# A change to a kernel

A Trainium2 kernel in raw Bass. Each change is traced through the code before it is run; then its result is given, and at the end why.

## The inputs

The reference program's inputs, by name, type and shape:

~~~text
x: float32 [3125, 256]
src: int32 [50000]
dst: int32 [50000]
edge_attr_2: float32 [50000, 2]
L0_gnn_W_forward: float32 [64, 256]
L0_gnn_W_reverse: float32 [64, 256]
L0_gnn_attn_forward: float32 [1, 4, 64]
L0_mix_Wq: float32 [4, 256, 256]
L0_mix_Wk: float32 [4, 256, 256]
L0_mix_Wv: float32 [4, 256, 256]
L0_mix_Wo: float32 [4, 256, 256]
L0_mix_bo: float32 [4, 256]
L0_mix_ln1_g: float32 [4, 256]
L0_mix_ln1_b: float32 [4, 256]
L0_mix_W1: float32 [4, 256, 1024]
L0_mix_b1: float32 [4, 1024]
L0_mix_W2: float32 [4, 1024, 256]
L0_mix_b2: float32 [4, 256]
L0_mix_ln2_g: float32 [4, 256]
L0_mix_ln2_b: float32 [4, 256]
L0_ffn_gate_w: float32 [256, 8]
L0_ffn_gate_b: float32 [8]
L0_ffn_W1: float32 [8, 256, 512]
L0_ffn_b1: float32 [8, 512]
L0_ffn_W2: float32 [8, 512, 256]
L0_ffn_b2: float32 [8, 256]
L1_gnn_weight: float32 [512, 256]
L1_gnn_bias: float32 [256]
L1_mix_w_qkv: float32 [256, 768]
L1_mix_b_qkv: float32 [768]
L1_mix_kln_g: float32 [32]
L1_mix_kln_b: float32 [32]
L1_mix_vln_g: float32 [32]
L1_mix_vln_b: float32 [32]
L1_mix_w1: float32 [256, 256]
L1_mix_b1: float32 [256]
L1_mix_w2: float32 [256, 256]
L1_mix_b2: float32 [256]
L1_ffn_Wr: float32 [256, 8]
L1_ffn_br: float32 [8]
L1_ffn_W1: float32 [8, 256, 256]
L1_ffn_b1: float32 [8, 256]
L1_ffn_g1: float32 [8, 256]
L1_ffn_be1: float32 [8, 256]
L1_ffn_m1: float32 [8, 256]
L1_ffn_v1: float32 [8, 256]
L1_ffn_W2: float32 [8, 256, 256]
L1_ffn_b2: float32 [8, 256]
L1_ffn_g2: float32 [8, 256]
L1_ffn_be2: float32 [8, 256]
L1_ffn_m2: float32 [8, 256]
L1_ffn_v2: float32 [8, 256]
L1_ffn_Wo: float32 [8, 256, 256]
L1_ffn_bo: float32 [8, 256]
~~~

## The kernel

This version passes the check below. Parts that the changes do not touch are left out, as marked.

~~~python
from contextlib import ExitStack, contextmanager
import concourse.bass as bass
from concourse import mybir
F32 = mybir.dt.float32
R32 = mybir.dt.float32r
I32 = mybir.dt.int32
ALU = mybir.AluOpType
ACT = mybir.ActivationFunctionType
AX = mybir.AxisListType
P = 128
D = 256
H = D // P
N = 3125
TP = 125
NT = N // TP
GT = 5
NG = NT // GT
TS = TP + 1
E = 50000
CH = 128
NCH = 400
RW = 100
RR = NCH // RW
CG = 10
NCG = NCH // CG
GC = CG // 2
PR = CG // 2
NPR = NCH // 2
W = 48
WS = 128
NW = 25
NP = NW * WS
MH = 4
# ... lines 34 to 39 left out
    def __call__(self, instruction, by=1):
# ... lines 41 to 62 left out
NL = 4
# ... lines 64 to 78 left out
UG = RR
UB = 2
# ... lines 81 to 87 left out
NUN = 32
UT = 2 * P
F_RET = F_MOE + NUN * MT
# ... lines 91 to 97 left out
NGR = (E + UG * CH - 1) // (UG * CH)
NGP = 60
NGA = NGR - NGP
W_KV = NGA - 2 * NG
NB_LOW = 2
LOW = NB_LOW * GT * TP
HALVES = (tuple(range(NB_LOW, NG)), tuple(range(NB_LOW)))
# ... lines 105 to 108 left out
NMA = 2 * NE * len(HALVES[0])
W_FIRST = [m for m, (e, g, u) in enumerate(UNIT_LIST) if g == UNIT_LIST[0 if m < NMA else NMA][1] and u == 0]
Y_TAB = Y_EXP + 2 * NUN
# ... lines 112 to 118 left out
def build(nc, ctx, a, out):
    def sem(name):
        return ctx.enter_context(nc.semaphore(name))
    def sb(name, shape, dt=F32, scope=ctx):
        return scope.enter_context(nc.sbuf_tensor(name, shape, dt))
# ... lines 124 to 126 left out
    table1 = dram("table1", (N, 2 * D))
    table2 = dram("table2", (N, D))
    yslots = dram("yslots", (NUN * UT, D))
    spill = dram("spill", (NCG, P, CG * MW))
    ident = sb("ident", [P, P])
    blocks = sb("blocks", [P, P])
# ... lines 133 to 136 left out
    srcT = sb("srcT", [P, NCH + 2 * CG], I32)
    relT = sb("relT", [P, NCH + UC])
    restT = sb("restT", [P, NCH])
    base_i = sb("base_i", [1, NPR], I32)
# ... lines 141 to 189 left out
    pg = ctx.enter_context(nc.psum_tensor("pg", [P, 1, 512], F32))
# ... lines 191 to 193 left out
    gat = sb("gat", [P, 2, GC, TW], F32, sg)
    m1 = sb("m1", [P, GC, MW], F32, sg)
    m2 = sb("m2", [P, 2, GC, MW], F32, sg)
# ... lines 197 to 311 left out
    b1u = sb("b1u", [P, NUN, MT], F32, s6m)
    tabi = sb("tabi", [P, 2 * NUN], I32, s6m)
    uei = sb("uei", [1, NUN], I32, s6m)
# ... lines 315 to 324 left out
    ue = sb("ue", [P, NUN], F32, s6m)
# ... lines 326 to 331 left out
    oha = sb("oha", [TP, 2, 2, GT, 2 * NUN], F32, s6m)
# ... lines 333 to 356 left out
    x_rows = sb("x_rows", [P, UB, UG, 2 * D], R32, s78)
    idx1 = sb("idx1", [P, UC], I32, s78)
    oh1 = sb("oh1", [P, UB, UG, TP], R32, s78)
# ... lines 360 to 364 left out
    rw = [sb(f"rw{k}", [P, H, D], R32, s7) for k in range(2)]
# ... lines 366 to 411 left out
    t_bank, a_bank, b_bank = pt[:, 0], pt[:, 1], pg[:, 0]
    def weights_of(m):
        e, g, u = UNIT_LIST[m]
        return e if m < NMA else NE + e
    def first_of(m):
        return 0 if m < NMA else NMA
    def last_of(m):
        return NMA - 1 if m < NMA else NM - 1
# ... lines 420 to 430 left out
    for m in range(2 * NG):
        if m == 0:
            R_A[m], F = F, F + 2
        if m + 1 < 2 * NG:
            R_A[m + 1], F = F, F + 2
        R_B[m], F = F, F + 2
    def y_head(h):
        return Y_AGG + h + (Y_ADDS[NMA] if h >= NTA else 0)
    def y_unit(m):
        return Y_AGG + (NTA if m < NMA else NT) + Y_ADDS[m]
    def d_done(m):
        return F_FFN1 + 4 + 4 * (m + 1)
    def first_tiles(m):
        return range(SUB[m % 2][1] - 1)
    def last_tile(m):
        return (SUB[m % 2][1] - 1,)
    def edge_group(n):
        return NGP + n if n < NGA else n - NGA
# ... lines 449 to 457 stand in the diff
    C_BIAS = [C_SOFT[0] + 1 + 3 * len(HALVES[0])]
    C_SOFT.append(C_BIAS[0] + len(HALVES[1]) + 1)
    C_BIAS.append(C_SOFT[1] + 1 + 3 * len(HALVES[1]))
    T_BIAS = [0, 1 + 3 * len(HALVES[0])]
    bias_items = [[(k, i) for k in range(len(half)) for i in range(3)] for half in HALVES]
    unit_banks = [[pa[:, i] for i in range(3)], [pt[:, i] for i in range(2)]]
    kv_banks = [pg[:, 0], pb[:, 1]]
    ret_banks = [pg[:, 0], pt[:, 0]]
    s_banks, v_bank = [pb[:, 0], pt[:, 0]], pt[:, 1]
    def win_bank(n):
        return (kv_banks if n < W_KV else ret_banks)[n % 2]
    s = {}
    for n in ("stage x_ld edge_ld w_ld const pool_w dve_w dve_go act_go pe_go "
              "mvr sdr hn_ready t_ps t_hi t_lo y_ps y_used row_st "
              "settle_DVE settle_PE settle_Pool settle_SP settle_Activation gat0 gat1 msg_ready msg_st0 msg_st1 "
              "msg_ld0 msg_ld1 msg_one oh_ready wm_ready ax_ready win_ps win_used "
              "g_ps g_used out_st "
              "up_ps gf_done f_hi f_lo act_used "
              "sm_ld bo_ld b2_ready wq_ld wvo_ld w1_ld w2_ld wq_hi wq_lo bq_go bq_ps bq_ev w1_hi w1_lo b1_ps b1_ready w1b w2_hi w2_lo "
              "n_st n_rs n_ap n_T n_hi n_lo h_st h_rs h_ap h_T h_hi h_lo q_sm q_T q_hi q_lo m_ps m_add "
              "kp_ps k_ev qp_ps q_ev kmax km_T km_red km_d km_go bc_ps k_sub k_corr k_exp q_sub q_exp "
              "t_acc cs_up tn_go tn_T ta_go cx_ps cx_go mo_ps mo_hi mo_lo d_ps d_add "
              "xin_ld p6_ld lg_go ex_go cw_go e_ready "
              "t1_st0 t1_st1 t1_st2 t1_st3 t1_st4 z_ready p7_ld kv_go sq_go kv_ready pe7 dve7 g7 "
              "ra_ld ra_used ra_oh ra_mm ra_w rb_ld rb_in rb_oh rb_mm rb_w rb_sum "
              "cwt cwg_in row_go rw0 rw1 rw2 rw3 rw4 o1_ready "
              "p9_ld f_ld0 f_ld1 f_split bn_go act9").split():
        s[n] = sem(n)
    past = {}
    for new, old, value in (("e_ld0", "wq_ld", 128), ("e_ld1", "bo_ld", 128), ("e_ld2", "wvo_ld", 128), ("e_ld3", "sm_ld", 320),
                            ("row2_st0", "row_st", 32 * NG + 16), ("row2_st1", "x_ld", 32), ("x_ld1", "p7_ld", 0), ("x_ld2", "p9_ld", 0),
                            ("x_ld3", "f_ld0", 0), ("x_ld4", "f_ld1", 0), ("be6_ld", "w_ld", 48),
                            ("tab_go", "tn_go", NL), ("acc1_0", "ta_go", NL), ("xg_ld0", "gat0", 16 * GC * NCG), ("xg_ld1", "gat1", 16 * GC * NCG),
                            ("xg_T", "n_T", 3 * NG * NL), ("xg_up", "n_hi", 3 * NG * NL),
                            ("yo_go", "m_add", 3 * NG * NL), ("uw_ld0", "msg_st0", 16 * NCG), ("uw_ld1", "msg_st1", 16 * NCG), ("uw_ld2", "msg_ld0", 8 * NCG), ("yo_st0", "w1_ld", 48), ("yo_st1", "w2_ld", 64),
                            ("cg_ld0", "rw0", 0), ("cg_ld1", "rw1", 0), ("cg_ld2", "rw2", 0), ("cg_ld3", "rw3", 0),
                            ("cg_used", "d_add", GT * NL * NG), ("tr_hi", "q_hi", 3 * NG * NL)):
        s[new], past[new] = s[old], value
    block = ctx.enter_context(nc.Block())
    xg = a["x"].rearrange("(g t p) d -> g p t d", g=NG, p=TP)
    og = out.rearrange("(g t p) d -> g p t d", g=NG, p=TP)
    def x_loaded(g):
        return s[f"x_ld{g}"] if g else s["x_ld"]
    def by_rows(dst, src_):
        for rows in (slice(0, 112), slice(112, TP)):
            yield dst[rows], src_[rows]
    def stage_end(eng, n):
        eng.drain().then_inc(s["stage"], 1)
        eng.wait_ge(s["stage"], 5 * n)
    def settle(eng):
        eng.sem_inc(s["settle_" + eng.engine.name], 1)
    def slot_free(t, j):
        return t + (2, 0, 1, 1, 1)[j]
    def hi_lo_products(ps, lhs, rhs, first=True, last=True):
        for n, (l, r) in enumerate(((0, 0), (0, 1), (1, 0))):
# ... lines 513 to 521 left out
    def expert_of(values, u):
        return bass.ds(values[u], 1)
    def unit_experts(engine):
        return [v for i in range(0, NUN, 8) for v in nc.values_load_multi_w_load_instructions(
            uei[0:1, i:i + 8], engines=[engine], min_val=0, max_val=NE - 1,
            skip_runtime_bounds_check_because="stage 6 makes it with a minimum of NE - 1 from sums of comparisons")[1]]
# ... lines 528 to 535 left out
    y_banks = [[pa[:, 0], pa[:, 1]], [pa[:, 2], pg[:, 0]]]
# ... lines 537 to 558 left out
    def _(sp):
# ... lines 560 to 569 left out
        def edge_rows(to, flat, first, n, at=0, size=row, k=1):
            sp.dma_start(to[first:first + n, at * k:(at + size) * k],
                         flat[(first * row + at) * k:((first + n - 1) * row + at + size) * k].rearrange("(p e) -> p e", p=n)
                         ).then_inc(s["edge_ld"], 16)
        def pad_rows(to, flat, k=1):
# ... lines 575 to 607 left out
        for n, name in enumerate(("ln1", "ln2")):
# ... lines 609 to 627 left out
        def store_message(i):
            sp.wait_ge(s["msg_ready"], i + 1)
            sp.dma_start(spill[i // 2][:, i % 2 * GC * MW:(i % 2 + 1) * GC * MW],
# ... lines 631 to 637 left out
        for k, (l, g) in enumerate(slots):
# ... lines 639 to 651 left out
        for b in range(2):
            sp.wait_ge(s[f"msg_st{b}"], 16 * NCG)
# ... lines 654 to 656 left out
        for to, of in by_rows(xin[:, :, :], a["x"].rearrange("(t p) d -> p t d", p=TP)):
            sp.dma_start(to, of).then_inc(s["xin_ld"], 16)
        with sp.Fori(1, NCG // 2) as i:
            for b in range(2):
                sp.wait_ge(s["win_ps"], (i * 2 + b - 1) * PR)
                sp.dma_start(msg[:, b].rearrange("p c f -> p (c f)"),
                             spill[bass.ds(i * 2 + b, 1)].rearrange("o p c -> p (o c)")).then_inc(s[f"msg_ld{b}"], 16)
        with sp.If(rest_flag(sp) == 1):
            sp.wait_ge(s["win_ps"], NPR)
            with sp.Fori(0, NCG) as n:
                sp.wait_ge(s["ra_used"], n + 1)
                sp.dma_start(msg[:, 0].rearrange("p c f -> p (c f)"),
                             spill[bass.ds(n, 1)].rearrange("o p c -> p (o c)")).then_inc(s["ra_ld"], 16)
# ... lines 670 to 687 left out
        for n in range(2):
            for k, name in enumerate(("g", "be", "m", "v", "b")):
# ... lines 690 to 692 left out
        sp.wait_ge(s["tab_go"], past["tab_go"] + 1)
# ... lines 694 to 701 left out
        for u in range(NUN):
            for i in range(2):
                sp.wait_ge(s["yo_go"], past["yo_go"] + 2 * u + i + 1)
                sp.dma_start(yslots[(2 * u + i) * P:(2 * u + i + 1) * P, :], yo[:, i, :]).then_inc(s[f"yo_st{i}"], 16)
            if u + 3 < NUN:
                up_weights(u + 3)
            if u == 0:
# ... lines 709 to 713 left out
                for n, part in enumerate("gb"):
# ... lines 715 to 725 left out
        for t in range(NT):
            sp.wait_ge(s["y_used"], 3 + Y_TAB + t + 1)
            for to, of in by_rows(table1[t * TP:(t + 1) * TP], trow1[:, t % GT, :, :].rearrange("p k d -> p (k d)").bitcast(F32)):
# ... lines 729 to 731 left out
        def expert_loads(w):
            if w:
                sp.wait_ge(s["f_split"], w)
            for k, name in enumerate(("W1", "W2", "Wo")):
# ... lines 736 to 756 left out
    def _(pool):
# ... lines 758 to 761 left out
        me(nc.gpsimd.memset(blocks[:, :], 1.0))
# ... lines 763 to 769 left out
        bl = blocks[:, :].rearrange("p (b e) -> p b e", e=32)
# ... lines 771 to 785 left out
        def fetch(i):
            if i >= 2:
                pool.wait_ge(s["msg_ready"], i - 1)
            if i >= 1:
                pool.wait_ge(s[f"gat{(i - 1) % 2}"], 16 * GC * ((i - 1) // 2 + 1))
            for c in range(GC):
                pool.indirect_dma_start(out=gat[:, i % 2, c, :], out_offset=None, in_=table0,
                                        in_offset=bass.IndirectOffsetOnAxis(ap=srcT[:, i * GC + c:i * GC + c + 1], axis=0)
# ... lines 794 to 811 left out
        def fetch_next(i):
            if i + 2 < 2 * NCG:
# ... lines 814 to 850 left out
        def weigh_hots(n):
# ... lines 852 to 854 left out
            for at in (slice(0, 4), slice(4, CG)):
                cols = slice(n * CG + at.start, n * CG + at.stop)
                k = at.stop - at.start
                nc.gpsimd.tensor_tensor(ohx[:, n % 2, at, 0:MH - 1, :], ohx[:, n % 2, at, MH:MH + 1, :].to_broadcast([P, k, MH - 1, W]),
                                        ex[:, cols, 0:MH - 1].unsqueeze(3).to_broadcast([P, k, MH - 1, W]),
                                        ALU.mult).then_inc(s["wm_ready"], 1)
        for n in range(NCG):
# ... lines 862 to 881 left out
        for b in range(2):
            pool.wait_ge(s[f"row2_st{b}"], past[f"row2_st{b}"] + 32 * len(range(b, NG, 2)))
        pool.wait_ge(s["tab_go"], past["tab_go"] + 2)
        for u in range(NUN):
            if u >= 2:
                pool.wait_ge(s["xg_T"], past["xg_T"] + u - 1)
            for i in range(2):
                pool.indirect_dma_start(out=xtok[:, u % 2 * 2 + i, :], out_offset=None, in_=table2,
                                        in_offset=bass.IndirectOffsetOnAxis(ap=tabi[:, 2 * u + i:2 * u + i + 1], axis=0)
# ... lines 891 to 894 left out
        for i in range(2):
            pool.wait_ge(s[f"yo_st{i}"], past[f"yo_st{i}"] + 16 * NUN)
        for t in range(NT):
            if t >= 4:
                pool.wait_ge(s["cg_used"], past["cg_used"] + t - 3)
            for k in range(2):
                pool.indirect_dma_start(out=cg_rows(t, k), out_offset=None, in_=yslots,
                                        in_offset=bass.IndirectOffsetOnAxis(ap=si[:, k * NT + t:k * NT + t + 1], axis=0)
                                        ).then_inc(s[f"cg_ld{t % 4}"], 16)
        with pool.If(rest_flag(pool) == 1):
            for j in range(GT):
                pool.wait_ge(s[f"t1_st{j}"], 32 * NG)
            with pool.Fori(0, NU) as n:
                pool.wait_ge(s["rb_in"], n + 1)
                settle(pool)
                for c in range(UC):
                    pool.indirect_dma_start(out=x_rows[:, 0, c, :].bitcast(F32), out_offset=None, in_=table1,
                                            in_offset=bass.IndirectOffsetOnAxis(ap=idx1[:, c:c + 1], axis=0)
                                            ).then_inc(s["rb_ld"], 16)
            pool.wait_ge(s["rb_sum"], 1)
        def fetch_groups(groups):
# ... lines 916 to 922 stand in the diff
                                            ).then_inc(s[f"rw{n % UB}"], 16)
        def out_root(h):
            t = TILES[h]
            pool.wait_ge(s["sq_go"], 2 * NT + h + 1)
            nc.gpsimd.tensor_tensor(ssr[:, t:t + 1], ss[:, t:t + 1], w_half[:, :], ALU.pow).then_inc(s["row_go"], 1)
        def row_root(h):
            t = TILES[h]
            pool.wait_ge(s["mvr"], Q_FFN1 + h + 1)
            me.link(pool, nc.gpsimd.tensor_tensor(w_rs[:, t:t + 1], w_ve[:, t:t + 1], w_half[:, :], ALU.pow))
            nc.gpsimd.tensor_tensor(w_nr[:, t:t + 1], w_nm[:, t:t + 1], w_rs[:, t:t + 1], ALU.mult).then_inc(s["sdr"], 1)
        def head_roots(first, end):
            for n in range(first, end + 2):
                if n - 2 >= first:
                    row_root(n - 2)
                if n < end:
                    out_root(n)
        for j in range(GT):
            pool.wait_ge(s[f"t1_st{j}"], 32 * NG)
        fetch_groups(range(NGA + UB))
        pool.wait_ge(s["act_used"], F_FFN1 + 4)
# ... lines 943 to 948 left out
        fetch_groups(range(NGA + UB, NGR))
# ... lines 950 to 952 left out
    def _(pe):
# ... lines 954 to 985 left out
        def turn_edges(r):
            pe.wait_ge(s["dve_go"], 3 + r)
            for k, rows in enumerate((srcf[:, r], relf[:, r], restf[:, r], attr_r[:, r, :, 0])):
# ... lines 989 to 992 left out
        def turn_bases():
            pe.wait_ge(s["dve_go"], 3 + RR)
            nc.tensor.matmul(pg[0:TP, 0, 0:RW], ones[0:RW, 0:TP], g_diag[:, :], start=True, stop=True)
            nc.tensor.transpose(pg[0:1, 0, P:P + RW], g_slot[:, :], ident[0:RW, 0:RW])
# ... lines 997 to 1024 left out
        def down(F, f, tiles, rhs, first, last, banks=unit_banks[0]):
# ... lines 1026 to 1088 left out
        def spread_max(l, g, ring):
            G = group(l, g)
            pe.wait_ge(s["km_go"], G + 1)
            nc.tensor.matmul(ring.take(pe)[0:TP, 0:D], ones[:, 0:TP], cm[:, :, :].rearrange("p h c -> p (h c)"),
                             start=True, stop=True).then_inc(s["bc_ps"], 1)
# ... lines 1094 to 1284 left out
        for n in range(NCG):
            b = n % 2
            pe.wait_ge(s["msg_one"], n + 1)
            for q in range(PR):
                pe.wait_ge(s["wm_ready"], 2 * n + (1 if q < 2 else 2))
                pe.wait_ge(s["ax_ready"], n * PR + q + 1)
                if n:
                    pe.wait_ge(s["win_used"], (n - 1) * PR + q + 1)
# ... lines 1293 to 1295 left out
                last.then_inc(s["win_ps"], 1)
        with pe.If(rest_flag(pe) == 1):
            pe.wait_ge(s["win_used"], NPR)
            with pe.Fori(0, NCG * NW) as w:
                for c in range(CG):
# ... lines 1301 to 1303 left out
                    nc.tensor.matmul(pg[0:MF + 1, 0, 0:WS], msg[:, 0, c, 0:MF + 1], ohs[:, :],
# ... lines 1305 to 1314 left out
        def x_cols(g, u, k, r):
            first, n = SUB[u]
            return xT[r][:, bass.ds(g, 1) if not isinstance(g, int) else slice(g, g + 1), k,
# ... lines 1318 to 1326 left out
        def tile_logits(n):
            g, j = divmod(n, GT)
# ... lines 1329 to 1342 left out
        for g in range(NG):
            pe.wait_ge(s["dve_go"], 9 + RR + g)
            for k in range(2):
                for j in range(GT):
                    last = nc.tensor.matmul(pg[:, 0, 0:2 * NUN], hot_b(g)[0:TP, k, j, :], oha[:, g % 2, k, j, :],
                                            start=g == 0 and k == 0 and j == 0, stop=g == NG - 1 and k == 1 and j == GT - 1)
            last.then_inc(s["pe_go"], 1)
        def x_turn(u):
            pe.wait_ge(s[f"xg_ld{u % 2}"], past[f"xg_ld{u % 2}"] + 32 * (u // 2 + 1))
            if u >= 2:
                pe.wait_ge(s["xg_up"], past["xg_up"] + u - 1)
# ... lines 1354 to 1358 left out
        def expert_up(u, f):
            F = F_MOE + u * MT + f
            pe.wait_ge(s["xg_up"], past["xg_up"] + u + 1)
            pe.wait_ge(s[f"uw_ld{u % 3}"], past[f"uw_ld{u % 3}"] + 16 * (u // 3 + 1))
# ... lines 1363 to 1367 left out
        def expert_down(u, f):
            F = F_MOE + u * MT + f
            pe.wait_ge(s["gf_done"], F + 3)
            if f == 0 and u >= 2:
                pe.wait_ge(s["yo_go"], past["yo_go"] + 2 * (u - 1))
# ... lines 1373 to 1385 left out
        pe.wait_ge(s["tab_go"], past["tab_go"] + 1)
        experts = unit_experts(mybir.EngineType.PE)
        for b in range(4):
            pe.wait_ge(s[f"e_ld{b}"], past[f"e_ld{b}"] + 32)
        pe.wait_ge(s["tab_go"], past["tab_go"] + 2)
# ... lines 1391 to 1393 left out
        for n in range(NUN * MT):
            u, f = divmod(n, MT)
            if n + 1 < NUN * MT:
                expert_up(*divmod(n + 1, MT))
            if f == 2 and u + 2 < NUN:
# ... lines 1399 to 1414 left out
            pe.wait_ge(s["y_used"], Y_TAB + t + 1)
            for h in range(H):
                last = hi_lo_products(pa[0:TP, t % 3, 0:D], lambda l: xT[l][:, t // GT, h, t % GT * TS:t % GT * TS + TP],
                                      lambda r: awx[r][:, h, :], h == 0, h == H - 1)
            last.then_inc(s["y_ps"], 1)
        for g in range(NG):
            for j in range(GT):
                turn_row(g * GT + j)
                if j:
                    table_product(g * GT + j - 1)
            table_product(g * GT + GT - 1)
        with pe.If(rest_flag(pe) == 1):
            with pe.Fori(0, NU * NT) as w:
                for c in range(UC):
                    pe.wait_ge(s["rb_oh"], w * UC + (c + 1))
                    for k in range(2):
                        last = nc.tensor.matmul(pb[0:TP, 0, 0:D], ohs1[:, 0:TP], x_rows[:, 0, c, k * D:(k + 1) * D],
                                                start=c == 0 and k == 0, stop=c == UC - 1 and k == 1)
                    last.then_inc(s["rb_mm"], 1)
        def group_sums(n, to):
            pe.wait_ge(*rows_landed(n))
            pe.wait_ge(s["o1_ready"], n + 1)
            for c in range(UG):
                for k in range(2):
                    last = nc.tensor.matmul(to, oh1[:, n % UB, c, :], x_rows[:, n % UB, c, k * D:(k + 1) * D],
                                            start=c == 0 and k == 0, stop=c == UG - 1 and k == 1)
            last.then_inc(s["win_ps"], 1)
        def windows(n):
            if n >= 2:
                pe.wait_ge(s["win_used"], groups_added(n - 1))
            group_sums(n, win_bank(n)[0:TP, 0:D])
        def kv_product(t, k):
            pe.wait_ge(s["y_used"], Y_L1 + 2 * t + k + 1)
            for h in range(H):
                last = hi_lo_products(pa[0:TP, (2 * t + k) % 3, 0:D], lambda l: xT[l][:, t // GT, h, t % GT * TS:t % GT * TS + TP],
                                      lambda r: kvw[r][:, h, k, :], h == 0, h == H - 1)
            last.then_inc(s["y_ps"], 1)
        def kv_sums(t):
            pe.wait_ge(s["kv_ready"], t + 1)
            j = t % GT
            at = {"start": t == 0, "stop": t == NT - 1}
            for h in range(H):
                nc.tensor.matmul(s_banks[h][:, 0:P + 1], kv[:, 4 * j + h, 0:P], kv[:, 4 * j + 2 + h, 0:P + 1], **at)
            nc.tensor.matmul(v_bank[:, 0:D].rearrange("p (h c) -> p h c", h=H), ones[0:TP, :], kv[:, 4 * j + 2:4 * j + 4, 0:P], **at
                             ).then_inc(s["g7"], 1)
        for _ in range(6):
            nc.tensor.matmul(pb[:, 1, 0:P], ones[:, :], ones[:, :], start=True, stop=True)
        pe.wait_ge(s["dve7"], 1)
        pe.wait_ge(s["t_lo"], T_L1 + NT + 2)
        for h in range(H):
# ... lines 1465 to 1489 left out
        pe.wait_ge(s["win_used"], groups_added(W_KV))
        def ret_a(m):
            g, u = divmod(m, 2)
            for f in range(2):
                up(R_A[m] + f, f, SUB[u][1] * TS, lambda l, k: rw[l][:, k, f * P:(f + 1) * P], lambda r, k: x_cols(g, u, k, r))
# ... lines 1495 to 1499 left out
        def ret_d(m):
            g, u = divmod(m, 2)
# ... lines 1502 to 1536 left out
        def gate_product(h):
            t = TILES[h]
            g, j = divmod(t, GT)
# ... lines 1540 to 1542 left out
            for k in range(H):
                last = hi_lo_products(pg[0:TP, 0, j * NE:(j + 1) * NE], lambda l: xT[l][:, g, k, j * TS:j * TS + TP],
# ... lines 1545 to 1568 left out
        def unit_d(m, tiles):
# ... lines 1570 to 1576 left out
            if m < first_of(m) + 2:
                pe.wait_ge(s["cw_go"], C_BIAS[m >= NMA])
# ... lines 1579 to 1581 left out
                                        lambda r: fw[w % 2][r][:, 2 * H + k, :], k == 0, k == H - 1)
                if i < SUB[u][1] - 1:
                    mm.then_inc(s["y_ps"], 1)
                else:
                    mm.then_inc(s["act_used"], 4)
        def bias_sums(b):
            pe.wait_ge(s["cw_go"], C_SOFT[b])
            pe.wait_ge(s["p9_ld"], 32 + 16 * 17)
            for k, g in enumerate(HALVES[b]):
                last = nc.tensor.transpose(pt[0:GT * NE, 0, k * P:k * P + TP], lg[:, g * GT:(g + 1) * GT, :].rearrange("p t e -> p (t e)"),
                                           ident[0:TP, 0:TP])
            last.then_inc(s["cwt"], 1)
            pe.wait_ge(s["cw_go"], C_SOFT[b] + 1)
            for q, (k, i) in enumerate(bias_items[b]):
                n = min(2, GT - 2 * i)
                if q >= 3:
                    pe.wait_ge(s["cw_go"], C_SOFT[b] + q - 1)
                nc.tensor.matmul(pa[0:TP, q % 3, 0:n * D], cwT[:, k, :], be5[i][:, :, :].rearrange("p t d -> p (t d)"),
                                 start=True, stop=True).then_inc(s["cwt"], 1)
        def window_burst(m):
            groups = burst(m)
            if not groups:
                return
            pe.wait_ge(s["win_used"], groups_added(groups[0]))
            for q, n in enumerate(groups):
                group_sums(n, pg[0:TP, 0, q * D:(q + 1) * D])
        for b, (first, end) in enumerate(((0, NMA), (NMA, NM))):
            pe.wait_ge(s["win_used"], groups_added(NGR if b else NGA))
            head(NTA if b else 0, NT if b else NTA)
            unit_a(first)
            bias_sums(b)
            for m in range(first, end):
                if m + 1 < end:
                    unit_a(m + 1)
                if m > first:
                    unit_d(m - 1, first_tiles(m - 1))
                window_burst(m)
                unit_b(m)
                if m > first:
                    unit_d(m - 1, last_tile(m - 1))
            unit_d(end - 1, first_tiles(end - 1))
            unit_d(end - 1, last_tile(end - 1))
        stage_end(pe, 5)
    @block.scalar
    def _(act):
        def root(q):
            act.wait_ge(s["mvr"], q + 1)
            nc.scalar.activation(sd[:, :], ve[:, :], ACT.Sqrt).then_inc(s["sdr"], 1)
        def upper(t, j, y, F=None, kept=None):
            act.wait_ge(s["t_ps"], t + 1 + GT)
            if y is not None:
                act.wait_ge(s["y_ps"], y)
            if F is not None:
                act.wait_ge(s["gf_done"], F + 2)
            if kept is not None:
                act.wait_ge(s["xT_ready"], kept + 1)
            nc.scalar.activation(hT[0][:, :, j, 0:TP],
# ... lines 1639 to 1828 left out
        for n in range(NCG):
# ... lines 1830 to 1854 left out
        act.wait_ge(s["tab_go"], past["tab_go"] + 2)
        for u in range(NUN):
# ... lines 1857 to 1861 left out
        act.nop().then_inc(s["f_hi"], NUN * MT)
        act.wait_ge(s["yo_go"], past["yo_go"] + 2 * NUN)
        act.wait_ge(s["y_ps"], Y_EXP + 2 * NUN)
        for i in range(2):
            act.wait_ge(s[f"yo_st{i}"], past[f"yo_st{i}"] + 16 * NUN)
# ... lines 1867 to 1881 left out
        for g in range(NG):
            t = g * GT
            act.wait_ge(s["row_go"], g + 1)
# ... lines 1885 to 1914 left out
        def unit_hidden(F, f, to, n, func, bias, scale=1.0, free=None):
# ... lines 1916 to 1920 left out
            if free is not None:
# ... lines 1922 to 1936 left out
        def split_upper(w, part):
# ... lines 1938 to 1941 left out
            at = slice(part * 3, part * 3 + 3)
            nc.scalar.activation(fw[w % 2][0][:, at, :], fraw[:, at, :], ACT.Copy).then_inc(s["e_ready"], 1)
# ... lines 1944 to 1990 left out
        for b, (first, end) in enumerate(((0, NMA), (NMA, NM))):
# ... lines 1992 to 2006 left out
    def _(dve):
# ... lines 2008 to 2113 left out
        def edge_columns(r):
            dve.wait_ge(s["pe_go"], 3 + r)
            cols = slice(r, NCH, RR)
            me(nc.vector.tensor_copy(srcT[:, cols], pb[:, 0, 0:RW]))
# ... lines 2118 to 2122 left out
            nc.vector.tensor_copy(base_i[:, r // 2:NPR:RR // 2], pb[0:1, 1, P:P + RW]).then_inc(s["dve_go"], 1)
        def edge_sides():
            dve.wait_ge(s["pe_go"], 3 + RR)
            me(nc.vector.tensor_scalar(side[:, 0, :], pg[0:TP, 0, 0:RW], rowf[0:TP, 0:1], None, ALU.is_gt))
            me(nc.vector.tensor_copy(slot_i[:, :], pg[0:1, 0, P:P + RW]))
# ... lines 2128 to 2161 left out
        def zt(t, n=1):
            part = z[:, t:t + n, :] if isinstance(t, int) else z[:, bass.ds(t, n), :]
            return part.rearrange("p o d -> p (o d)") if n == 1 else part
        def tile_of(x, t, lo, hi):
            part = x[:, t:t + 1, lo:hi] if isinstance(t, int) else x[:, bass.ds(t, 1), lo:hi]
# ... lines 2167 to 2171 left out
        def add_y(y, k, out_ap, in_ap, F=None):
            if F is None:
# ... lines 2174 to 2178 left out
        def split(out_, in_, scale=None):
            if scale is None:
# ... lines 2181 to 2185 left out
        me(nc.vector.memset(srcT[:, NCH:NCH + 2 * CG], 0))
# ... lines 2187 to 2247 left out
        def ffn_add(l, g, t):
# ... lines 2249 to 2253 left out
            at = z[:, g * GT + t, :]
            nc.vector.tensor_tensor(at, at, d_banks[(G * GT + t) % 3][0:TP, 0:D], ALU.add).then_inc(s["d_add"], 1)
# ... lines 2256 to 2282 left out
        def k_subtract(l, g, bank=a_bank):
            G = group(l, g)
            dve.wait_ge(s["bc_ps"], G + 1)
# ... lines 2286 to 2314 left out
        def mix_matrix(l):
# ... lines 2316 to 2324 left out
            nc.vector.tensor_tensor(cx[:, :, :], a_bank[:, 0:H * P].rearrange("p (h c) -> p h c", h=H),
                                    blocks[:, :].unsqueeze(1).to_broadcast([P, H, P]), ALU.mult).then_inc(s["cx_go"], 1)
# ... lines 2327 to 2357 left out
        def message(i):
            b = i % 2
            dve.wait_ge(s[f"gat{b}"], (i // 2 + 1) * 16 * GC)
            if i >= 2:
                dve.wait_ge(s[f"msg_st{b}"], i // 2 * 16)
            weight = [dirT[:, k, i * GC:(i + 1) * GC].unsqueeze(2).to_broadcast([P, GC, MW]) for k in range(2)]
# ... lines 2364 to 2368 left out
            me(nc.vector.scalar_tensor_tensor(score[:, i * GC:(i + 1) * GC, :], m2[:, b, :, MF:MW], 0.2, m2[:, b, :, MF:MW], ALU.mult, ALU.max))
        def score_max(k):
            first, last = (msg_first[group(k, 0)] if k else 0), (msg_first[group(k + 1, 0)] if k + 1 < NL else 2 * NCG)
            me.join(dve)
            me(nc.vector.tensor_reduce(hpart[:, k, :], score[:, first * GC:last * GC, :].rearrange("p c h -> p h c"), AX.X, ALU.max))
# ... lines 2374 to 2563 left out
        def add_windows(n, starts):
            for q, at in enumerate(starts):
                dve.wait_ge(s["win_ps"], n * PR + q + 1)
                if n * PR + q:
                    dve.wait_ge(s["win_used"], n * PR + q)
                nc.vector.tensor_tensor(acc[:, :, bass.ds(at, W)], acc[:, :, bass.ds(at, W)],
                                        wbank[q][0:MF + 1, 0:(MH + 1) * W].rearrange("p (k n) -> p k n", k=MH + 1),
                                        ALU.add).then_inc(s["win_used"], 1)
        one_hots(0)
        for n in range(NCG):
            if n + 1 < NCG:
# ... lines 2575 to 2580 left out
        dve.wait_ge(s["win_used"], NPR)
        dve.wait_ge(s["act_go"], 2 + MH)
        dve.nop().then_inc(s["win_used"], PR)
        def rest_one_hots(k, column, nodes, one_hot, free, ready):
            dve.wait_ge(free, k + 1)
            settle(dve)
            nc.vector.tensor_tensor(one_hot[:, 0:TP], nodes[:, 0:TP], restT[:, bass.ds(column, 1)].to_broadcast([P, TP]),
                                    ALU.is_equal).then_inc(ready, 1)
        with dve.If(rest_flag(dve) == 1):
            mr = Tally(s["ra_w"])
            dve.nop().then_inc(s["ra_mm"], 1)
            with loop(dve, NCG, (mr, 2 + (CG + 3) * NW)) as n:
# ... lines 2593 to 2600 left out
                with loop(dve, NW, (mr, CG + 3)) as w:
                    for c in range(CG):
                        dve.wait_ge(s["ra_mm"], (n * NW + w) * CG + (c + 1))
                        settle(dve)
                        mr.link(dve, nc.vector.tensor_tensor(ohs[:, :], iow[:, :], restT[:, bass.ds(n * CG + c, 1)].to_broadcast([P, WS]),
                                                             ALU.is_equal))
                        nc.vector.tensor_tensor(ohr, ohs[:, :].unsqueeze(1).to_broadcast([P, MH, WS]),
                                                ex[:, bass.ds(n * CG + c, 1), :].rearrange("p o h -> p (o h)").unsqueeze(2).to_broadcast([P, MH, WS]),
# ... lines 2609 to 2611 left out
                    at = acc[:, 0:MH, bass.ds(w * WS, WS)]
                    mr(nc.vector.tensor_tensor(at, at, pb[0:MF + 1, 0, 0:MH * WS].rearrange("p (k n) -> p k n", k=MH), ALU.add))
                    at = acc[:, MH:MH + 1, bass.ds(w * WS, WS)].rearrange("p o n -> p (o n)")
                    mr(nc.vector.tensor_tensor(at, at, pg[0:MF + 1, 0, 0:WS], ALU.add))
# ... lines 2616 to 2620 left out
        def sums(t):
# ... lines 2622 to 2631 left out
        inverted = invert(0, sums(0))
        for t in range(NT):
            if t + 1 < NT:
                summed = sums(t + 1)
# ... lines 2636 to 2654 left out
        def add_weighted(y, bank, j, t, done=None):
            if done is None:
# ... lines 2657 to 2673 left out
        def gate_apply(g):
# ... lines 2675 to 2677 left out
            if g >= 2:
                dve.wait_ge(s[f"row2_st{g % 2}"], past[f"row2_st{g % 2}"] + 32 * (g // 2))
# ... lines 2680 to 2743 left out
        for b in range(2):
            dve.wait_ge(s[f"row2_st{b}"], past[f"row2_st{b}"] + 32 * len(range(b, NG, 2)))
        slot_of = [s12[:, 1 + n, :].rearrange("p (k t) -> p k t", k=2) for n in range(2)]
        by_unit = [P, NUN, NE]
        hits = fs[:, :, :, :].rearrange("p k t e -> p (k t e)")[:, 0:NUN * NE].rearrange("p (u e) -> p u e", e=NE)
        own = scan[:, 0].rearrange("p t e -> p (t e)")[:, 0:NUN * NE].rearrange("p (u e) -> p u e", e=NE)
        def experts_of_units():
            me.link(dve, nc.vector.tensor_tensor(hits, iota[:, 0:NUN].unsqueeze(2).to_broadcast(by_unit),
# ... lines 2752 to 2755 left out
        for g in range(NG):
# ... lines 2757 to 2761 left out
            hot_a = [TP, 2, GT, 2 * NUN]
# ... lines 2763 to 2765 left out
            me.link(dve, nc.vector.tensor_tensor(oha[:, g % 2], iota[0:TP, 0:2 * NUN].unsqueeze(1).unsqueeze(1).to_broadcast(hot_a),
# ... lines 2767 to 2771 left out
        dve.wait_ge(s["be6_ld"], past["be6_ld"] + 32)
# ... lines 2773 to 2776 left out
        dve.wait_ge(s["tab_go"], past["tab_go"] + 1)
        nc.vector.tensor_copy(tabi[:, :], pg[:, 0, 0:2 * NUN]).then_inc(s["tab_go"], 1)
        experts = unit_experts(mybir.EngineType.DVE)
        def x_keep(u):
            dve.wait_ge(s["xg_T"], past["xg_T"] + u + 1)
# ... lines 2782 to 2784 left out
        def keep_y(u):
            for i in range(2):
# ... lines 2787 to 2791 left out
                if u:
                    dve.wait_ge(s[f"yo_st{i}"], past[f"yo_st{i}"] + 16 * u)
# ... lines 2794 to 2819 left out
        for u in range(NUN):
            if u:
                keep_y(u - 1)
            if u + 2 < NUN:
# ... lines 2824 to 2833 left out
        keep_y(NUN - 1)
        dve.nop().then_inc(s["f_lo"], NUN * MT)
        dve.nop().then_inc(s["y_used"], 2 * NUN)
# ... lines 2837 to 2839 left out
        def lower_rows(t):
            dve.wait_ge(s["t_hi"], T_L1 + t + 3)
            at = slice(t % GT * TS, t % GT * TS + TP)
            nc.vector.tensor_tensor(xT[1][:, t // GT, :, at], pt[:, t % 2, 0:H * P].rearrange("p (h c) -> p h c", h=H)[:, :, 0:TP],
                                    xT[0][:, t // GT, :, at], ALU.subtract).then_inc(s["t_lo"], 1)
        def table_lower(t):
            dve.wait_ge(s["tr_hi"], past["tr_hi"] + t + 1)
            nc.vector.tensor_tensor(trow1[:, t % GT, 1, :], pa[0:TP, t % 3, 0:D], trow1[:, t % GT, 0, :], ALU.subtract).then_inc(s["y_used"], 1)
        def row_scales(g):
# ... lines 2849 to 2851 left out
            nc.vector.scalar_tensor_tensor(r7[:, 1, tiles], mv[:, :, 0], -1.0, r7[:, 0, tiles], ALU.mult, ALU.mult).then_inc(s["row_go"], 1)
            me(nc.vector.tensor_scalar(r7[:, 2, tiles], r7[:, 0, tiles], 1.0, None, ALU.add))
        dve.wait_ge(s["hn_ready"], T_L1 + 1)
        for g in range(NG):
            before = (g - 1) * GT
            for j in range(GT):
                t = g * GT + j
                dve.wait_ge(s[f"cg_ld{t % 4}"], past[f"cg_ld{t % 4}"] + 32 * (t // 4 + 1))
# ... lines 2860 to 2869 left out
                dve.wait_ge(s["cg_used"], past["cg_used"] + t + 1)
# ... lines 2871 to 2878 left out
                table_lower(before + GT - 2)
        row_scales(NG - 1)
        table_lower(NT - GT - 1)
        def one_hots1(n):
            if n < NGR:
                at = edge_group(n) * UG
                nc.vector.tensor_tensor(oh1[:, n % UB], iota[:, 0:TP].unsqueeze(1).to_broadcast([P, UG, TP]),
                                        posT[:, at:at + UG].unsqueeze(2).to_broadcast([P, UG, TP]), ALU.is_equal).then_inc(s["o1_ready"], 1)
        starts = {}
        def window_start(n):
            first, end = (0, NGA) if n < NGA else (NGA, NGR)
            if (n - first) % 10 == 0:
                k = min(10, end - n)
                regs = nc.values_load_multi_w_load_instructions(
                    slot_i[0:1, edge_group(n):edge_group(n) + k], engines=[mybir.EngineType.DVE], min_val=0, max_val=NT - 1,
                    skip_runtime_bounds_check_because="stage 1 makes it from a count of NT - 1 comparisons")[1]
                for i in range(k):
                    starts[n + i] = regs[i]
            return starts[n]
        def add_group(n, sums, last=None):
            at, g = window_start(n), edge_group(n)
            dve.wait_ge(s["win_ps"], NPR + (n if last is None else last) + 1)
            dve.wait_ge(s["win_used"], groups_added(n))
            for k in range(2):
                to = acc1[:, k:k + NT, :][:, bass.ds(at, 1), :].rearrange("p o d -> p (o d)")
                nc.vector.scalar_tensor_tensor(to, sums, side[:, 1 - k, g:g + 1], to, ALU.mult, ALU.add).then_inc(s["win_used"], 1)
        def add_windows1(n):
            add_group(n, win_bank(n)[0:TP, 0:D])
            one_hots1(n + UB)
        def add_burst(groups):
            for q, n in enumerate(groups):
                add_group(n, pg[0:TP, 0, q * D:(q + 1) * D], groups[-1])
                one_hots1(n + UB)
        for t in range(NT - GT, NT):
            lower_rows(t)
            if t > NT - GT:
                table_lower(t - 1)
        for n in range(UB):
            one_hots1(n)
        table_lower(NT - 1)
        dve.wait_ge(s["p7_ld"], 32 + 16 * 27)
        me(nc.vector.tensor_tensor(bsum[:, :], bs2[:, 0, :], bs2[:, 1, :], ALU.add))
        me(nc.vector.memset(kv[:, :, P:P + 1], 1.0))
        me.join(dve)
        dve.nop().then_inc(s["dve7"], 1)
        dve.wait_ge(s["acc1_0"], past["acc1_0"] + 1)
        with dve.If(rest_flag(dve) == 1):
            mr = Tally(s["rb_w"])
            dve.nop().then_inc(s["rb_mm"], 1)
            with loop(dve, NU, (mr, 1 + 2 * NT)) as n:
                dve.wait_ge(s["rb_mm"], n * (NT * UC) + 1)
                settle(dve)
                nc.vector.tensor_copy(idx1[:, :], srcT[:, bass.ds(n * UC, UC)]).then_inc(s["rb_in"], 1)
# ... lines 2932 to 2935 left out
                with loop(dve, NT, (mr, 2)) as w:
# ... lines 2937 to 2940 left out
                    at_ = acc1[:, bass.ds(w, 1), :].rearrange("p o d -> p (o d)")
# ... lines 2942 to 3015 left out
        for h in range(H):
            me(nc.vector.scalar_tensor_tensor(kva[:, h, :], kva[:, h, :], 1.0 / N, blocks[:, :], ALU.mult, ALU.mult))
# ... lines 3018 to 3022 left out
        for h in range(H):
            at = slice(h * P, (h + 1) * P)
            rest = slice((1 - h) * P, (2 - h) * P)
            me(nc.vector.tensor_tensor(rwf[:, h, at], pa[:, h, at], ident[:, :], ALU.add))
            me(nc.vector.tensor_copy(rwf[:, h, rest], pa[:, h, rest]))
        me.join(dve)
        split([w[:, :, :] for w in rw], rwf[:, :, :])
# ... lines 3030 to 3040 left out
        def ret_add(m):
            g, u = divmod(m, 2)
# ... lines 3043 to 3058 left out
        def split_lower(w, part):
            dve.wait_ge(s["e_ready"], 2 * w + part + 1)
            at = slice(part * 3, part * 3 + 3)
            low = nc.vector.tensor_tensor(fw[w % 2][1][:, at, :], fraw[:, at, :], fw[w % 2][0][:, at, :], ALU.subtract)
# ... lines 3063 to 3074 left out
        def out_rows(h):
            t = TILES[h]
            dve.wait_ge(s["row_go"], NG + h + 1)
# ... lines 3078 to 3082 left out
        def out_lower(h):
            t = TILES[h]
            dve.wait_ge(s["t_hi"], T_FFN1 + h + 3)
            at = slice(t % GT * TS, t % GT * TS + TP)
            nc.vector.tensor_tensor(xT[1][:, t // GT, :, at], pt[:, h % 2, 0:H * P].rearrange("p (h c) -> p h c", h=H)[:, :, 0:TP],
                                    xT[0][:, t // GT, :, at], ALU.subtract).then_inc(s["t_lo"], 1)
        def logits(k):
            g = TILES[k * GT] // GT
            dve.wait_ge(s["lg_go"], (k + 1) * GT)
            nc.vector.tensor_tensor(lg[:, g * GT:(g + 1) * GT, :], pg[0:TP, 0, 0:GT * NE].rearrange("p (t e) -> p t e", e=NE),
# ... lines 3093 to 3117 left out
        def bias_adds(b):
            dve.wait_ge(s["cwt"], T_BIAS[b] + 1)
            n = len(HALVES[b])
            nc.vector.tensor_copy(cwT[:, 0:n, :], pt[0:GT * NE, 0, 0:n * P].rearrange("p (k c) -> p k c", c=P)[:, :, 0:TP]).then_inc(s["cw_go"], 1)
            lower_a(NMA * b)
            for q, (k, i) in enumerate(bias_items[b]):
                n = min(2, GT - 2 * i)
                t = HALVES[b][k] * GT + 2 * i
                dve.wait_ge(s["cwt"], T_BIAS[b] + 2 + q)
                nc.vector.tensor_tensor(z[:, t:t + n, :], z[:, t:t + n, :], pa[0:TP, q % 3, 0:n * D].rearrange("p (t d) -> p t d", d=D),
                                        ALU.add).then_inc(s["cw_go"], 1)
            dve.wait_ge(s["cw_go"], C_BIAS[b])
        for b, (first, end) in enumerate(((0, NMA), (NMA, NM))):
            head(NTA if b else 0, NT if b else NTA)
            gate_softmax(2 + 2 * b, slice(HALVES[b][0] * GT, (HALVES[b][-1] + 1) * GT))
            bias_adds(b)
            for m in range(first, end):
                if m + 1 < end:
                    lower_a(m + 1)
                if m > first:
                    dve.wait_ge(s["y_used"], 3 + y_unit(m - 1))
                    add_unit(m - 1, first_tiles(m - 1))
                add_burst(burst(m))
                lower_b(m)
                if m > first:
                    add_unit(m - 1, last_tile(m - 1))
                w = weights_of(m)
                part = m - W_FIRST[w]
                if part in (0, 1) and w + 1 < 2 * NE:
                    split_lower(w + 1, part)
            add_unit(end - 1, first_tiles(end - 1))
            add_unit(end - 1, last_tile(end - 1))
        stage_end(dve, 5)
def kernel(**inputs):
    import numpy as _np
    import concourse.bacc as _bacc
    from concourse import mybir as _mybir
    from concourse.bass_utils import run_bass_kernel_spmd as _run
    nc = _bacc.Bacc("TRN2", target_bir_lowering=False, num_devices=1, dynamic_dma_scratch_size=4096)
    arrays, args = {}, {}
    for name, value in inputs.items():
        v = _np.ascontiguousarray(value)
# ... lines 3160 to 3165 left out
~~~

## The check

Each version is built for the chip and then run in the instruction-level simulator with its race detector on. The run must end, and the outputs must be finite and agree with the reference within bounds. A version can fail by a data race, a semaphore race, a deadlock, NaN or inf, wrong values, a read of memory that it has not written, or a refusal by the build. The simulator fills memory that was never written with NaN and refuses most reads of bytes that still belong to an earlier tile. The race detector takes semaphore waits and drains, with what follows from them, as order. Queue order serves between TensorE's matmuls and transposes, except in the row-tile case below; on another engine it does not order a compute instruction's write after an earlier compute instruction's read, whatever the distance. It also counts as data races, when nothing orders them, two engines on one PSUM bank and 32-partition quadrant, reads included; two matmuls from different row tiles of one tiling mode into one bank and quadrant; and two Pool instructions in which different Q7 cores both read or both write the same 16 partitions, the cores being counted from each operand's start partition. A wait on an engine's compute instruction covers its earlier compute instructions. Most reads of SBUF or PSUM bytes last written under another tensor's name are refused, padding included.

## Change 1, to the kernel above

~~~diff
--- before.py
+++ after.py
@@ -449,9 +449,9 @@
     def burst(m):
         k = NGA + m // 4 * 5 + m % 4
         return range(k, k + (2 if m % 4 == 3 else 1)) if m < NMA else range(0)
-    def rows_landed(n):
+    def rows_landed(n, blocks=UG):
         b = n % UB
-        return s[f"rw{b}"], 16 * UG * (n // UB + 1) + len(range(b, NT, 4)) * 32
+        return s[f"rw{b}"], 16 * UG * (n // UB) + 16 * blocks + len(range(b, NT, 4)) * 32
     def groups_added(n):
         return NPR + PR + 2 * n
     C_SOFT = [len(HALVES[0]) + 1]
@@ -916,7 +916,11 @@
             for n in groups:
                 if n >= UB:
                     pool.wait_ge(s["win_ps"], NPR + n - UB + 1)
+                if n:
+                    pool.wait_ge(*rows_landed(n - 1, 3))
                 for c in range(UG):
+                    if c == 2:
+                        pool.wait_ge(*rows_landed(n, 1))
                     at = edge_group(n) * UG + c
                     pool.indirect_dma_start(out=x_rows[:, n % UB, c, :].bitcast(F32), out_offset=None, in_=table1,
                                             in_offset=bass.IndirectOffsetOnAxis(ap=srcT[:, at:at + 1], axis=0)
~~~

### Trace

1. Hunk by hunk.
 - Hunk 1: `rows_landed(n, blocks=UG)` now returns semaphore `rw{b}` with `16 * UG * (n // UB) + 16 * blocks + len(range(b, NT, 4)) * 32`.
 - Hunk 2a, in `fetch_groups` on Pool: for n > 0, a new wait `rows_landed(n - 1, 3)` before the group's gathers.
 - Hunk 2b: at `c == 2`, a new wait `rows_landed(n, 1)` between the second and third gather. The buffers `x_rows[:, n % UB, c, :]` and `srcT` columns are unchanged.

2. Do existing users of `rows_landed` still get their old threshold? UG = RR = 400 // 100 = 4 and UB = 2. The old form is 64 * (n // 2 + 1) + base; the new default is 64 * (n // 2) + 64 + base.
 - n=0: 64 both ways. n=1: 64. n=50: 1664. n=97 (NGR = ceil(50000/512) = 98): 64*48+64 = 3136, old 64*49 = 3136.
 - Base for b=0: t = 0,4,..,24 gives 7, so 224. Base for b=1: t = 1,5,..,21 gives 6, so 192.
 PE's `pe.wait_ge(*rows_landed(n))` in `group_sums` therefore still requires all four gathers, and no matmul reads `x_rows` early.

3. The parameter name `blocks` shadows the SBUF tensor `blocks` only inside `rows_landed`, whose body uses just the integer. The build has no reason to object there.

4. Can the new waits block for ever? Each looks only at gathers already issued on Pool.
 - n=0: `if n` is false. c=0 and c=1 are issued, then the wait is rw0 >= 224+16 = 240. The two gathers bring 32, so it passes.
 - n=1: the wait is rw0 >= 224+48 = 272, with four gathers (64) issued. Then, after two gathers of its own, rw1 >= 192+16 = 208.
 - n=2: win_ps >= NPR+1 first, then rw1 >= 192+48 = 240, then at c=2 rw0 >= 224+64+16 = 304.
 - n=40, the first of the second call: n-1 = 39 was issued by `fetch_groups(range(NGA + UB))`, so rw1 >= 192+64*19+48 = 1456 is reachable.
 - n=97: rw0 for group 96 is 224+64*48+48 = 3344, reachable. No cycle appears.

5. Are the earlier increments on `rw0` settled before n=0? The alias `cg_ld0` = `rw0` gets 32 for each of seven tiles. DVE waits on `cg_ld{t % 4}` at 32 * (t // 4 + 1) before using each tile, and the table1 stores come after `y_used`. Pool waits `t1_st{j}` >= 32 * NG before `fetch_groups`. The base of 224 is thus complete before the first row gather.

6. Which increments can satisfy rw0 >= 240 at n=0, c=2? Gathers c=0 and c=1 were issued back to back by `pool.indirect_dma_start(...)`, each with `.then_inc(s[f"rw{n % UB}"], 16)` on the same semaphore, and no wait lies between them. The DMA page of the Trainium skill says a DMA's 16 is made of increments by engines that finish independently, that nothing orders DMAs across the 16 engines, and that two DMAs sharing one semaphore can fill each other's count. The 16 above base can therefore come from c=0, from c=1, or from a mixture. Issue order on Pool does not choose between them.

7. The same question for `rows_landed(n - 1, 3)`. At n=1 the target is 272 = 224 + 48. Gathers c=2 and c=3 of group 0 are in flight, and neither c=0 nor c=1 is proven complete, since the wait at 240 had two possible sources. Any 48 of the 64 increments meets it. At n=2 the rw1 target of 240 has the same shape. Only a threshold equal to all that has been issued, as in PE's 64-step waits, has a unique set of contributors.

8. Does the ambiguity damage data? Slot reuse for n >= 2 is still guarded by `pool.wait_ge(s["win_ps"], NPR + n - UB + 1)`, which follows PE's full wait and reads. The gathers write separate c slices, and PE waits for the full 64. Values would stay right and no memory race is added. The issue is confined to the waits themselves, and the check counts a wait that different increments can meet as a failure in its own right.

9. Weighing: thresholds for consumers, reachability and slot reuse all hold. The partial-count waits on a semaphore with several gathers outstanding do not: the first is rw0 >= 240 in group 0, met on every schedule, and it recurs in every group. No earlier fault is seen. The forecast is a semaphore race reported at that Pool wait; the remaining doubt is whether the detector treats gathers of one Pool queue as completing in order.

Verdict before the run: it fails with a semaphore race (chance of passing: 13 in 100).

### Result

The version failed with a semaphore race.

~~~text
SemaphoreRace: Pool (I-3435) waits for semaphore $242 rw0 >= 240, which can be met by Pool (I-3429) (incremented it to 240) and also by Pool (I-3432) (incremented it to 256): on hardware the wait may pass after either.
~~~

## Trying a fix

Step 6 found this fault: I-3429 and I-3432 are likely gathers c=0 and c=1 of group 0, and `rows_landed(n, 1)` is the rw0 >= 240 wait. Step 7 found its twin, `rows_landed(n - 1, 3)`. Each wait must count every gather issued on its semaphore.

~~~diff
--- before.py
+++ after.py
@@ -918,8 +918,8 @@
                     pool.wait_ge(s["win_ps"], NPR + n - UB + 1)
                 if n:
-                    pool.wait_ge(*rows_landed(n - 1, 3))
+                    pool.wait_ge(*rows_landed(n - 1))
                 for c in range(UG):
                     if c == 2:
-                        pool.wait_ge(*rows_landed(n, 1))
+                        pool.wait_ge(*rows_landed(n, 2))
                     at = edge_group(n) * UG + c
                     pool.indirect_dma_start(out=x_rows[:, n % UB, c, :].bitcast(F32), out_offset=None, in_=table1,
~~~

In group 0 the waits become rw0 >= 256 after two gathers and rw0 >= 288 before group 1, exactly what has been issued. Every later increment on `rw0` or `rw1` is issued after the wait, so none can stand in for a counted one. Pool still bounds its outstanding gathers, now at two. The waits need only gathers already issued, so no deadlock follows, and PE's thresholds stay. The remaining risk is a fault hidden in left-out lines. Chance of passing: 95 in 100.

The patched version passed the check.

The run confirms in the simulator, not on a chip, that the patch removes the race. It cures it: both Pool waits stay and count all that was issued. "must count every gather issued on its semaphore" is too strong; an uncounted gather ordered after the counted ones, or separate semaphores, would serve. It gives up the one gather of group n - 1 meant to stay in flight beside group n, and the one of c=0 and c=1 meant to stay in flight beside c=2; at most two are outstanding, where change 1 was meant to allow four. No run tested either edit alone.

## Why change 1 failed

A wait for a count is sound when each increment it leaves out is ordered after the wait or after the increments it counts. That an issue order gives neither for DMAs on one semaphore follows from the Trainium skill's DMA page. Before the change Pool had no such wait, and PE's counted the whole group.

On a chip the wait could pass with neither gather complete, but nothing relies on it. Only the checker objects.

The trace in hindsight. The forecast was right. Step 6 decided it: two unseparated gathers on `rw0`, with 240 one increment above the base of 224; step 8 kept the damage out of the data. Recounted, the bases 224 and 192, then 272, 240 and 304 for the next groups, 1456 at n=40 and 3344 at n=97 agree with the code. Step 7's "Only a threshold equal to all that has been issued" is too strong: an increment left out is safe if it is ordered after the counted ones. Step 5 leans on left-out DVE lines; the message's values support its base. The doubt closing step 9 is settled: for this wait the checker does not take the increments of the two gathers, though both are on one Pool queue, as landing in order.

To carry over. When a change adds a wait for part of the DMAs in flight on one semaphore, list every increment still outstanding at that wait. Unless the DMAs it leaves out are ordered after the counted ones, a threshold below the total issued can be met by a different DMA than intended. Place the wait where it counts all that has been issued, order the uncounted DMAs after the counted ones, or give each DMA waited for singly its own semaphore.
